# A change to a kernel

A Trainium2 kernel in Tile for eight cores. Each change is traced through the code before it is run; then its result is given, and at the end why.

## The reference

~~~python
import numpy as np
import jax
import jax.numpy as jnp
def _softmax(x, axis=-1):
    return jax.nn.softmax(x, axis=axis)
def _gelu(x):
    return jax.nn.gelu(x, approximate=True)
def _silu(x):
    return jax.nn.silu(x)
def _sigmoid(x):
    return jax.nn.sigmoid(x)
def _layernorm(x, axis=-1, eps=1e-05):
    m = jnp.mean(x, axis=axis, keepdims=True)
    v = jnp.var(x, axis=axis, keepdims=True)
    return (x - m) / jnp.sqrt(v + eps)
def _scatter_add(tgt, idx, src, axis=0):
    return tgt.at[idx].add(src)
def _segment_sum(src, seg, n):
    return jax.ops.segment_sum(src, seg, n)
kernel_name = 'mk_xattn_ffn_d1_seqx_r8_e41e6f'
def setup_float32(seed: int=0):
    np.random.seed(seed)
    _w = jnp.asarray
    def _rec_inputs():
        import jax
        import jax.numpy as jnp
        _rk = jax.random.key(0)
        x = 7.22e-05 + 1 * jax.random.normal(jax.random.fold_in(_rk, 1), (32, 64, 256), jnp.float32)
        _lenS = 64 - jax.random.randint(jax.random.fold_in(_rk, 7), (32,), 0, max(1, 64 // 4) + 1, jnp.int32)
        _lenS2 = 64 - jax.random.randint(jax.random.fold_in(_rk, 8), (32,), 0, max(1, 64 // 4) + 1, jnp.int32)
        _ctx_2048P = jax.random.normal(jax.random.fold_in(_rk, 11), (32, 16, 256), jnp.float32)
        _ctx_2048c = jax.random.dirichlet(jax.random.fold_in(_rk, 511), 0.3 * jnp.ones((16,), jnp.float32), (32, 64))
        _ctx_2048t = jnp.einsum('bsk,bkd->bsd', _ctx_2048c, _ctx_2048P)
        _ctx_2048t = _ctx_2048t * jax.lax.rsqrt(jnp.mean(jnp.square(_ctx_2048t)) + 1e-12) * 0.953939
        ctx_2048 = 4.13588e-05 + 0.999923 * (_ctx_2048t + 0.3 * jax.random.normal(jax.random.fold_in(_rk, 611), (32, 64, 256), jnp.float32))
        return (x, ctx_2048)
    x, ctx_2048 = _rec_inputs()
    def _L0_xattn_setup():
        import jax, jax.numpy as jnp
        import numpy as np
        N_HEAD = 8
        key = jax.random.key(0)
        k1, k2, k3 = jax.random.split(key, 3)
        b, d, m = (4, 128, 256)
        c, n = (128, 256)
        q = jax.random.normal(k1, (b, d, m), dtype=jnp.float32)
        k = jax.random.normal(k2, (d // d * b, d, n), dtype=jnp.float32).reshape(b, d, n)
        v = jax.random.normal(k3, (b, c, n), dtype=jnp.float32)
        return {'q': q, 'k': k, 'v': v}
    _L0_xattn_all = _L0_xattn_setup()
    _L0_xattn_in = {k: v for k, v in _L0_xattn_all.items() if k in ()}
    del _L0_xattn_all
    def _L0_ffn_setup():
        import jax, jax.numpy as jnp
        import numpy as np
        NUM_EXPERTS = 8
        TOP_K = 2
        EMB = 256
        MLP = 512
        B, S = (4, 128)
        key = jax.random.key(0)
        ks = jax.random.split(key, 5)
        scale_x = 1.0
        return {'x': jax.random.normal(ks[0], (B, S, EMB), dtype=jnp.float32), 'gate_kernel': jax.random.normal(ks[1], (EMB, NUM_EXPERTS), dtype=jnp.float32) / np.sqrt(EMB), 'w0_kernel': jax.random.normal(ks[2], (NUM_EXPERTS, EMB, MLP), dtype=jnp.float32) / np.sqrt(EMB), 'w1_kernel': jax.random.normal(ks[3], (NUM_EXPERTS, EMB, MLP), dtype=jnp.float32) / np.sqrt(EMB), 'wo_kernel': jax.random.normal(ks[4], (NUM_EXPERTS, MLP, EMB), dtype=jnp.float32) / np.sqrt(MLP)}
    _L0_ffn_all = _L0_ffn_setup()
    _L0_ffn_in = {k: v for k, v in _L0_ffn_all.items() if k in ('gate_kernel', 'w0_kernel', 'w1_kernel', 'wo_kernel')}
    del _L0_ffn_all
    return {'x': x, 'ctx_2048': ctx_2048, 'L0_ffn_gate_kernel': _L0_ffn_in['gate_kernel'], 'L0_ffn_w0_kernel': _L0_ffn_in['w0_kernel'], 'L0_ffn_w1_kernel': _L0_ffn_in['w1_kernel'], 'L0_ffn_wo_kernel': _L0_ffn_in['wo_kernel']}
def reference_float32(x, ctx_2048, L0_ffn_gate_kernel, L0_ffn_w0_kernel, L0_ffn_w1_kernel, L0_ffn_wo_kernel):
    import jax
    import jax.numpy as jnp
    def _L0_xattn_ref(q, k, v):
        import jax, jax.numpy as jnp
        import numpy as np
        N_HEAD = 8
        b, d, m = q.shape
        c = v.shape[1]
        h = N_HEAD
        qh = q.reshape(b * h, d // h, m)
        kh = k.reshape(b * h, d // h, -1)
        vh = v.reshape(b * h, c // h, -1)
        scale = 1.0 / jnp.sqrt(jnp.asarray(d // h, dtype=q.dtype))
        qk = jnp.einsum('bdm,bdn->bmn', qh, kh) * scale
        sm = jax.nn.softmax(qk, axis=-1)
        ret = jnp.einsum('bmn,bcn->bcm', sm, vh)
        return ret.reshape(b, c, m)
    def _L0_ffn_ref(x, gate_kernel, w0_kernel, w1_kernel, wo_kernel):
        import jax, jax.numpy as jnp
        import numpy as np
        NUM_EXPERTS = 8
        TOP_K = 2
        EMB = 256
        MLP = 512
        B, S = (4, 128)
        gate_logits = jnp.einsum('bsd,de->bse', x, gate_kernel)
        top_k_weights, top_k_indices = jax.lax.top_k(gate_logits, TOP_K)
        top_k_weights = jax.nn.softmax(top_k_weights.astype(jnp.float32), axis=-1).astype(x.dtype)
        one_hot = jax.nn.one_hot(top_k_indices, NUM_EXPERTS, dtype=x.dtype)
        combine = jnp.einsum('bsk,bske->bse', top_k_weights, one_hot)
        h0 = jnp.einsum('bsd,edm->bsem', x, w0_kernel)
        h1 = jnp.einsum('bsd,edm->bsem', x, w1_kernel)
        inter = jax.nn.silu(h0) * h1
        out = jnp.einsum('bse,bsem,emd->bsd', combine, inter, wo_kernel)
        return out
    x = x + _L0_xattn_ref(_layernorm(x, axis=-1), ctx_2048, ctx_2048)
    x = x + _L0_ffn_ref(_layernorm(x, axis=-1), L0_ffn_gate_kernel, L0_ffn_w0_kernel, L0_ffn_w1_kernel, L0_ffn_wo_kernel)
    return x
_drawn_inputs = setup_float32
def setup_float32(seed=0):
    import zlib
    import numpy as np
    out = dict(_drawn_inputs(seed))
    spreads = {}
    factors = {}
    for name, (base, spread) in spreads.items():
        noise = np.random.default_rng([zlib.crc32(name.encode()), seed]).standard_normal(out[name].shape)
        drawn = base * np.exp(spread * noise) if base else spread * noise
        out[name] = jnp.asarray(drawn.astype(out[name].dtype))
    for name, factor in factors.items():
        out[name] = (out[name] * factor).astype(out[name].dtype)
    return out
def setup_inputs():
    return {k: jnp.asarray(v).astype(jnp.bfloat16) for k, v in setup_float32(0).items()}
def reference(**inputs):
    out = reference_float32(**{k: v.astype(jnp.float32) for k, v in inputs.items()})
    return jax.tree.map(lambda v: v.astype(jnp.bfloat16), out)
~~~

## The kernel

This version passes the check below.

~~~python
import numpy as np
from concourse import mybir, bass
ACT = mybir.ActivationFunctionType
ALU = mybir.AluOpType
BF = mybir.dt.bfloat16
F32 = mybir.dt.float32
I32 = mybir.dt.int32
NE, D, M = 8, 256, 512
NT, NH, C = 2, 16, 64
NWARM = 8
def input_shard_spec():
    m = ("core_a", "core_b", "hbm")
    return {"x": (m, None, None), "ctx_2048": (m, None, None)}
def _consts():
    p = np.arange(128)
    ident = np.eye(128)
    tri = (p[:, None] < p[None, :]).astype(np.float32) - 256.0 * np.eye(128)
    hm = (p[:, None] // 8 == np.arange(NH)[None, :]).astype(np.float32)
    iota = np.broadcast_to(np.arange(C) - 256.0, (128, C))
    ones = np.full((128, 128), 1.0 / D)
    return hm, np.concatenate([ident, tri, iota, ones], axis=1)
def kernel(tc, ins, outs):
    nc = tc.nc
    x, ctx = ins["x"], ins["ctx_2048"]
    gate, w0, w1, wo = (ins["L0_ffn_" + n + "_kernel"] for n in ("gate", "w0", "w1", "wo"))
    out = outs[0]
    import ml_dtypes
    hm_np, k_np = _consts()
    kd = nc.inline_tensor(k_np.astype(ml_dtypes.bfloat16), name="kconst")
    hd = nc.inline_tensor(hm_np.astype(np.float32), name="kheads")
    KW = k_np.shape[1]
    ENG = mybir.EngineType
    with tc.tile_pool(name="cst", bufs=1) as cst, tc.tile_pool(name="wts", bufs=1) as wts, \
            tc.tile_pool(name="act", bufs=1) as act, tc.tile_pool(name="pt", bufs=4) as ptp, \
            tc.tile_pool(name="ps", bufs=3, space=bass.MemoryType.PSUM) as ps, \
            tc.tile_pool(name="po", bufs=1, space=bass.MemoryType.PSUM) as po, \
            tc.tile_pool(name="pm", bufs=1, space=bass.MemoryType.PSUM) as pm:
        xs = act.tile([128, NT, 256], BF, name="xs")
        cs = act.tile([128, NT, 256], BF, name="cs")
        kc = cst.tile([128, KW], BF, name="kc")
        hm = cst.tile([128, NH], F32, name="hm")
        gb = wts.tile([128, 2, NE], BF, name="gb")
        xv = x[:, :, :].flatten_outer_dims().rearrange("(t p) d -> p t d", t=NT)
        cv = ctx[:, :, :].flatten_outer_dims().rearrange("(t p) d -> p t d", t=NT)
        nc.sync.dma_start(out=xs[:, 0], in_=xv[:, 0])
        nc.scalar.dma_start(out=cs[:], in_=cv)
        nc.sync.dma_start(out=hm[:], in_=hd[:, :])
        nc.sync.dma_start(out=xs[:, 1], in_=xv[:, 1])
        nc.sync.dma_start(out=kc[:], in_=kd[:, :])
        nc.sync.dma_start(out=gb[:], in_=gate[:, :].rearrange("(k p) e -> p k e", p=128))
        ident, tri = kc[:, 0:128], kc[:, 128:256]
        iota, ones = kc[:, 256:256 + C], kc[:, 256 + C:384 + C]
        w0s, w1s, wos = [], [], []
        for e in range(NE):
            a = wts.tile([128, 2, M], BF, name=f"w0_{e}")
            b = wts.tile([128, 2, M], BF, name=f"w1_{e}")
            c = wts.tile([128, 4, D], BF, name=f"wo_{e}")
            nc.sync.dma_start(out=a[:], in_=w0[e].rearrange("(k p) m -> p k m", p=128))
            nc.sync.dma_start(out=b[:], in_=w1[e].rearrange("(k p) m -> p k m", p=128))
            nc.sync.dma_start(out=c[:], in_=wo[e].rearrange("(k p) d -> p k d", p=128))
            w0s.append(a), w1s.append(b), wos.append(c)
        warm = cst.tile([128, 512], BF, name="warm")
        e0 = cst.tile([128, 2], F32, name="e0")
        eps = cst.tile([128, 1], F32, name="eps")
        q = act.tile([128, NT, 256], BF, name="q")
        kms = [[act.tile([128, 256], BF, name=f"km{t}_{h}") for h in range(NH)] for t in range(NT)]
        vT = [act.tile([128, 2, NH, 9], BF, name=f"vT{t}") for t in range(NT)]
        xT = [act.tile([128, 2, 128], BF, name=f"xT{t}") for t in range(NT)]
        gh = wts.tile([128, 2, NE], BF, name="gh")
        gl = wts.tile([128, 2, NE], BF, name="gl")
        mv = [act.tile([128, 2], F32, name=f"mv{t}") for t in range(NT)]
        rs = [act.tile([128, 1], F32, name=f"rs{t}") for t in range(NT)]
        x1 = [act.tile([128, 256], F32, name=f"x1_{t}") for t in range(NT)]
        xg = [[act.tile([128, NE, C], BF, name=f"xg{t}{c}") for c in range(2)] for t in range(NT)]
        DT = [act.tile([128, 4, 128], BF, name=f"DT{t}") for t in range(NT)]
        mine = [act.tile([128, 256], BF, name=f"mine{t}") for t in range(NT)]
        every = [act.tile([128, 8, 256], BF, name=f"every{t}") for t in range(NT)]
        V, A, G, PE = nc.vector, nc.scalar, nc.gpsimd, nc.tensor
        def stats(src, dst, tag):
            st = act.tile([128, 6], F32, name="st" + tag)
            V.bn_stats(st[:], src)
            yield
            V.bn_aggr(dst, st[:])
        def rsqrt_steps(dst, var, tag):
            v = act.tile([128, 1], F32, name="v" + tag)
            y = act.tile([128, 1], F32, name="y" + tag)
            z = act.tile([128, 1], F32, name="z" + tag)
            a = act.tile([128, 1], F32, name="a" + tag)
            b = act.tile([128, 1], F32, name="b" + tag)
            V.tensor_scalar(v[:], var, 1e-5, 256.0, ALU.add, ALU.mult)
            yield
            V.tensor_scalar(y[:].bitcast(I32), v[:].bitcast(I32), -0.5, float(0x5F3759DF), ALU.mult, ALU.add)
            yield
            V.scalar_tensor_tensor(a[:], y[:], v[:], y[:], ALU.mult, ALU.mult)
            yield
            V.scalar_tensor_tensor(z[:], a[:], -3.0, y[:], ALU.add, ALU.mult)
            yield
            V.scalar_tensor_tensor(b[:], z[:], v[:], z[:], ALU.mult, ALU.mult)
            yield
            V.scalar_tensor_tensor(dst, b[:], -12.0, z[:], ALU.add, ALU.mult)
        def mkq(t):
            V.tensor_scalar(q[:, t], xs[:, t], mv[t][:, 0:1], rs[t][:], ALU.subtract, ALU.mult)
        def mkkm(t, h, eng=V):
            eng.tensor_scalar_mul(kms[t][h][:], cs[:, t, :], hm[:, h:h + 1])
        def mkT(src, tag):
            tp = (pm if tag == "m" else po).tile([128, NT, 2, 128], BF, name="tp", tag=tag)
            for t in range(NT):
                for c in range(2):
                    PE.transpose(tp[:, t, c, :], src[:, t, c * 128:(c + 1) * 128], ident)
            return tp
        def cpv(tp, t):
            V.tensor_copy(vT[t][:, :, :, 0:8], tp[:, t].rearrange("p c (h e) -> p c h e", e=8))
        def mkgate():
            gm = pm.tile([128, NE], F32, name="gm", tag="m")
            gf = wts.tile([128, 2, NE], F32, name="gf")
            for c in range(2):
                PE.matmul(gm[:], ones, gb[:, c, :], start=c == 0, stop=c == 1)
            V.tensor_tensor(gf[:], gb[:], gm[:].unsqueeze(1).broadcast_to([128, 2, NE]), ALU.subtract)
            V.tensor_copy(gh[:], gf[:])
            V.tensor_tensor(gl[:], gf[:], gh[:], ALU.subtract)
        class Chain:
            def __init__(self, t, ops):
                self.t, self.ops = t, ops
                self.it = self.run()
            def step(self, n=1):
                for _ in range(n):
                    next(self.it, None)
            def run(self):
                t, ops = self.t, self.ops
                rc = act.tile([128, 2, NH], F32, name=f"rc{t}")
                on = act.tile([128, 2, NH, 8], BF, name=f"on{t}")
                V.reciprocal(rc[:], ops[:, :, :, 8])
                V.tensor_tensor(on[:], ops[:, :, :, 0:8],
                                rc[:].unsqueeze(3).broadcast_to([128, 2, NH, 8]), ALU.mult)
                onf = on[:].rearrange("p c h e -> p c (h e)")
                yield "on"
                tpo = pm.tile([128, 256], BF, name="tpo", tag="m")
                for mc in range(2):
                    PE.transpose(tpo[:, mc * 128:(mc + 1) * 128], onf[:, mc], ident)
                V.tensor_tensor(x1[t][:], tpo[:], xs[:, t], ALU.add)
                lg = pm.tile([128, NE], F32, name="lg", tag="m")
                k = 0
                for src in (xT[t][:], onf):
                    for c in range(2):
                        for g in (gh, gl):
                            PE.matmul(lg[:], src[:, c, :], g[:, c, :], start=k == 0, stop=k == 7)
                            k += 1
                L = act.tile([128, NE], F32, name=f"L{t}")
                mx = act.tile([128, 8], F32, name=f"mx{t}")
                mask = act.tile([128, NE], BF, name=f"mask{t}")
                mv2 = act.tile([128, 2], F32, name=f"mv2{t}")
                rs2 = act.tile([128, 1], F32, name=f"rs2{t}")
                xh = act.tile([128, 256], BF, name=f"xh{t}")
                sg = stats(x1[t][:], mv2[:], f"h{t}")
                next(sg)
                V.tensor_copy(L[:], lg[:])
                next(sg, None)
                V.max(mx[:], L[:])
                rq = rsqrt_steps(rs2[:], mv2[:, 1:2], f"h{t}")
                next(rq)
                V.tensor_scalar(mask[:], L[:], mx[:, 1:2], None, ALU.is_ge)
                next(rq)
                yield "mask"
                pp = pm.tile([128, NE], F32, name="pp", tag="m")
                PE.matmul(pp[:], tri, mask[:], start=True, stop=True)
                next(rq)
                next(rq)
                Dm = act.tile([128, NE, C], BF, name=f"D{t}")
                V.tensor_tensor(Dm[:], iota.unsqueeze(1).broadcast_to([128, NE, C]),
                                pp[:].unsqueeze(2).broadcast_to([128, NE, C]), ALU.is_equal)
                next(rq)
                next(rq, None)
                V.tensor_scalar(xh[:], x1[t][:], mv2[:, 0:1], rs2[:], ALU.subtract, ALU.mult)
                dd = act.tile([128, 1], F32, name=f"dd{t}")
                V.scalar_tensor_tensor(dd[:], mx[:, 0:1], mx[:, 1:2], rs2[:], ALU.subtract, ALU.mult)
                yield "xh"
                xp = ps.tile([128, 2, NE, C], F32, name="xp", tag="s")
                for c in range(2):
                    PE.matmul(xp[:, c].rearrange("p e s -> p (e s)"), xh[:, c * 128:(c + 1) * 128],
                              Dm[:].rearrange("p e s -> p (e s)"), start=True, stop=True)
                if t == 0:
                    V.tensor_copy(xg[t][0][:], xp[:, 0])
                else:
                    A.copy(xg[t][0][:], xp[:, 0])
                V.tensor_copy(xg[t][1][:], xp[:, 1])
                yield "xg"
                th = act.tile([128, 1], F32, name=f"th{t}")
                A.activation(th[:], dd[:], ACT.Tanh, scale=0.5)
                c2 = act.tile([128, 1], F32, name=f"c2{t}")
                cw = act.tile([128, NE], F32, name=f"cw{t}")
                V.tensor_scalar(c2[:], th[:], -0.5, 0.5, ALU.mult, ALU.add)
                V.tensor_scalar(cw[:], L[:], mx[:, 0:1], th[:], ALU.is_ge, ALU.mult)
                cwb = act.tile([128, NE], BF, name=f"cwb{t}")
                V.tensor_scalar(cwb[:], cw[:], c2[:], None, ALU.add)
                Dw = act.tile([128, NE, C], BF, name=f"Dw{t}")
                V.tensor_tensor(Dw[:], Dm[:], cwb[:].unsqueeze(2).broadcast_to([128, NE, C]), ALU.mult)
                yield "dw"
                dt_ = pm.tile([128, 4, 128], BF, name="dt_", tag="m")
                for k in range(4):
                    PE.transpose(dt_[:, k], Dw[:, 2 * k:2 * k + 2, :].rearrange("p e s -> p (e s)"), ident)
                A.copy(DT[t][:], dt_[:])
                yield "dt"
        class Moe:
            def __init__(self, t):
                self.t = t
                self.hp, self.its = {}, {}
                self.ysb = [act.tile([128, 256], BF, name=f"ysb{t}{k}") for k in range(4)]
                self.acc = None
            def h(self, k, mcs=range(4)):
                t = self.t
                if k not in self.hp:
                    self.hp[k] = ps.tile([128, 2, 4, 2, C], F32, name="hp", tag="s")
                for wi, ws in ((0, w0s), (1, w1s)):
                    for j in range(2):
                        e = 2 * k + j
                        for mc in mcs:
                            for c in range(2):
                                PE.matmul(self.hp[k][:, wi, mc, j, :], ws[e][:, c, mc * 128:(mc + 1) * 128],
                                          xg[t][c][:, e, :], start=c == 0, stop=c == 1)
            def g(self, k, mcs=range(4)):
                lo, hi = mcs[0], mcs[-1] + 1
                if k not in self.its:
                    self.its[k] = [None] * 4
                si = ptp.tile([128, 4, 2, C], BF, name="si")
                it = ptp.tile([128, 4, 2, C], BF, name="it")
                A.activation(si[:, lo:hi], self.hp[k][:, 0, lo:hi], ACT.Silu)
                V.tensor_tensor(it[:, lo:hi], si[:, lo:hi], self.hp[k][:, 1, lo:hi], ALU.mult)
                for mc in mcs:
                    self.its[k][mc] = it
            def y(self, k, mcs=range(4)):
                if mcs[0] == 0:
                    self.yp = ps.tile([128, 256], F32, name="yp", tag="s")
                for mc in mcs:
                    for j in range(2):
                        PE.matmul(self.yp[j * 64:(j + 1) * 64, :], self.its[k][mc][:, mc, j, :],
                                  wos[2 * k + j][:, mc, :], start=mc == 0, stop=mc == 3)
                if mcs[-1] == 3:
                    A.copy(self.ysb[k][:], self.yp[:])
            def s(self, k):
                if self.acc is None:
                    self.acc = po.tile([128, 256], F32, name="acc", tag="o")
                PE.matmul(self.acc[:], DT[self.t][:, k, :], self.ysb[k][:], start=k == 0, stop=k == 3)
            def fin(self):
                V.tensor_tensor(mine[self.t][:], x1[self.t][:], self.acc[:], ALU.add)
        ops_t, pts = {}, {}
        def S(i):
            t, g = divmod(i, 8)
            sp = ps.tile([128, 2, 2, 256], F32, name="sp", tag="s")
            for j in range(2):
                h = 2 * g + j
                for c in range(2):
                    PE.matmul(sp[:, j, c, :], kms[t][h][:, c * 128:(c + 1) * 128], q[:, t, :],
                              start=True, stop=True)
            pt = ptp.tile([128, 2, 2, 256], BF, name="pt")
            A.activation(pt[:], sp[:], ACT.Exp, scale=8.0 ** -0.5)
            pts[i] = pt
        def AV(i):
            t, g = divmod(i, 8)
            if g == 0:
                ops_t[t] = po.tile([128, 2, NH, 9], F32, name="ops", tag="o")
            for j in range(2):
                h = 2 * g + j
                for mc in range(2):
                    for c in range(2):
                        PE.matmul(ops_t[t][:, mc, h, :], pts[i][:, j, c, mc * 128:(mc + 1) * 128],
                                  vT[t][:, c, h, :], start=c == 0, stop=c == 1)
        with tc.collective(replica_groups=[list(range(8))], shared_outs=[e[:] for e in every], sems=2) as cc:
            with tc.manual_schedule(engines={ENG.PE, ENG.Activation, ENG.DVE}):
                V.memset(warm[:], 0.0)
                V.memset(e0[:], 1.0)
                V.memset(eps[:], 1e-5)
                G.memset(vT[0][:], 1.0)
                G.memset(vT[1][:], 1.0)
                A.activation(e0[:, 0:1], e0[:, 1:2], ACT.Sqrt)
                wp = pm.tile([128, 512], F32, name="wp", tag="m")
                for i in range(NWARM):
                    PE.matmul(wp[:], warm[:, 0:128], warm[:], start=True, stop=True)
                s0 = stats(xs[:, 0], mv[0][:], "q0")
                next(s0), next(s0, None)
                A.activation(rs[0][:], mv[0][:, 1:2], ACT.Sqrt, bias=eps[:])
                A.activation(e0[:, 0:1], e0[:, 1:2], ACT.Exp)
                tv = mkT(cs, "m")
                tx = mkT(xs, "o")
                mkkm(0, 0)
                V.reciprocal(rs[0][:], rs[0][:])
                mkkm(0, 1)
                mkq(0)
                s1 = stats(xs[:, 1], mv[1][:], "q1")
                mkkm(0, 2), mkkm(0, 3)
                cpv(tv, 0)
                for h in range(8, 16):
                    mkkm(1, h, G)
                S(0)
                S(1)
                V.tensor_copy(xT[0][:], tx[:, 0])
                V.tensor_copy(xT[1][:], tx[:, 1])
                next(s1)
                mkkm(0, 4)
                next(s1, None)
                mkkm(0, 5)
                cpv(tv, 1)
                r1 = rsqrt_steps(rs[1][:], mv[1][:, 1:2], "q1")
                for h in range(6, 16):
                    mkkm(0, h)
                    next(r1, None)
                mkq(1)
                for i in range(2, 5):
                    S(i)
                    AV(i - 2)
                mkgate()
                for h in range(8):
                    mkkm(1, h)
                for i in range(5, 10):
                    S(i)
                    AV(i - 2)
                c0 = Chain(0, ops_t[0])
                m0, m1 = Moe(0), Moe(1)
                c0.step()
                S(10)
                AV(8)
                S(11)
                c0.step()
                AV(9)
                S(12)
                AV(10)
                c0.step()
                S(13)
                AV(11)
                S(14)
                AV(12)
                c0.step()
                S(15)
                AV(13)
                A.activation(e0[:, 0:1], e0[:, 1:2], ACT.Silu)
                c0.step()
                m0.h(0)
                AV(14)
                AV(15)
                c1 = Chain(1, ops_t[1])
                c1.step()
                m0.h(1)
                m0.g(0)
                c1.step()
                c0.step()
                m0.h(2)
                m0.y(0)
                m0.g(1)
                c1.step()
                m0.h(3)
                m0.y(1)
                m0.s(0)
                c1.step()
                m0.g(2)
                m0.y(2)
                m0.s(1)
                m0.g(3)
                c1.step()
                m1.h(0)
                m0.y(3)
                m0.s(2)
                c1.step()
                m1.g(0)
                m1.h(1)
                m0.s(3)
                m0.fin()
                m1.g(1)
                m1.y(0)
                m1.h(2)
                m1.g(2)
                m1.y(1)
                m1.s(0)
                m1.h(3, [0, 1])
                m1.g(3, [0, 1])
                m1.h(3, [2, 3])
                m1.g(3, [2, 3])
                m1.y(2)
                m1.s(1)
                m1.y(3, [0, 1])
                m1.s(2)
                m1.y(3, [2, 3])
                m1.s(3)
                m1.fin()
            ov = out[:, :, :].flatten_outer_dims().rearrange("(r t p) d -> p t r d", t=NT, p=128)
            for t in range(NT):
                cc.remote_dma_broadcast_einops(every[t][:], mine[t][:], remote_sem=cc.sems[t],
                                               repeat="R P F -> S P R F")
            for t in range(NT):
                cc.wait_inc(cc.sems[t], 16, acquire=[every[t][:]])
                nc.sync.dma_start(out=ov[:, t], in_=every[t][:])
~~~

## The check

Each version is built for the chip and then run in the instruction-level simulator with its race detector on. The run must end, and the outputs must be finite and agree with the reference within bounds. A version can fail by a data race, a semaphore race, a deadlock, NaN or inf, wrong values, a read of memory that it has not written, or a refusal by the build. The simulator fills memory that was never written with NaN and refuses most reads of bytes that still belong to an earlier tile. Tile gives a tile its slot at its first write; tiles of one tag take their slots in the order in which the code first writes them, while other ready work may be reordered; a deadlock over slots is found when the kernel is built. The race detector takes semaphore waits and drains, with what follows from them, as order. Queue order serves between TensorE's matmuls and transposes, except in the row-tile case below; on another engine it does not order a compute instruction's write after an earlier compute instruction's read, whatever the distance. It also counts as data races, when nothing orders them, two engines on one PSUM bank and 32-partition quadrant, reads included; two matmuls from different row tiles of one tiling mode into one bank and quadrant; and two Pool instructions in which different Q7 cores both read or both write the same 16 partitions, the cores being counted from each operand's start partition. A wait on an engine's compute instruction covers its earlier compute instructions. Most reads of SBUF or PSUM bytes last written under another tensor's name are refused, padding included.

## Change 1, to the kernel above

~~~diff
--- before.py
+++ after.py
@@ -70,7 +70,7 @@
         gl = wts.tile([128, 2, NE], BF, name="gl")
         mv = [act.tile([128, 2], F32, name=f"mv{t}") for t in range(NT)]
         rs = [act.tile([128, 1], F32, name=f"rs{t}") for t in range(NT)]
-        x1 = [act.tile([128, 256], F32, name=f"x1_{t}") for t in range(NT)]
+        x1 = act.tile([128, 256], F32, name="x1_0")
         xg = [[act.tile([128, NE, C], BF, name=f"xg{t}{c}") for c in range(2)] for t in range(NT)]
         DT = [act.tile([128, 4, 128], BF, name=f"DT{t}") for t in range(NT)]
         mine = [act.tile([128, 256], BF, name=f"mine{t}") for t in range(NT)]
@@ -121,127 +121,166 @@
         class Chain:
             def __init__(self, t, ops):
                 self.t, self.ops = t, ops
-                self.it = self.run()
-            def step(self, n=1):
-                for _ in range(n):
-                    next(self.it, None)
-            def run(self):
+            def norm(self):
                 t, ops = self.t, self.ops
                 rc = act.tile([128, 2, NH], F32, name=f"rc{t}")
                 on = act.tile([128, 2, NH, 8], BF, name=f"on{t}")
                 V.reciprocal(rc[:], ops[:, :, :, 8])
                 V.tensor_tensor(on[:], ops[:, :, :, 0:8],
                                 rc[:].unsqueeze(3).broadcast_to([128, 2, NH, 8]), ALU.mult)
-                onf = on[:].rearrange("p c h e -> p c (h e)")
-                yield "on"
-                tpo = pm.tile([128, 256], BF, name="tpo", tag="m")
+                self.onf = on[:].rearrange("p c h e -> p c (h e)")
+            def resid(self):
+                t = self.t
+                if t == 1:
+                    self.acc = po.tile([128, 256], F32, name="acc1", tag="o")
+                    tgt = self.acc
+                else:
+                    tgt = pm.tile([128, 256], F32, name="xps", tag="m")
                 for mc in range(2):
-                    PE.transpose(tpo[:, mc * 128:(mc + 1) * 128], onf[:, mc], ident)
-                V.tensor_tensor(x1[t][:], tpo[:], xs[:, t], ALU.add)
-                lg = pm.tile([128, NE], F32, name="lg", tag="m")
+                    o = tgt[:, mc * 128:(mc + 1) * 128]
+                    PE.matmul(o, xT[t][:, mc], ident, start=True, stop=False)
+                    PE.matmul(o, self.onf[:, mc], ident, start=False, stop=True)
+                if t == 0:
+                    V.tensor_copy(x1[:], tgt[:])
+                    self.x1 = x1[:]
+                else:
+                    self.x1 = tgt[:]
+            def logit(self):
+                t = self.t
+                self.lg = pm.tile([128, NE], F32, name="lg", tag="m")
                 k = 0
-                for src in (xT[t][:], onf):
+                for src in (xT[t][:], self.onf):
                     for c in range(2):
                         for g in (gh, gl):
-                            PE.matmul(lg[:], src[:, c, :], g[:, c, :], start=k == 0, stop=k == 7)
+                            PE.matmul(self.lg[:], src[:, c, :], g[:, c, :], start=k == 0, stop=k == 7)
                             k += 1
-                L = act.tile([128, NE], F32, name=f"L{t}")
-                mx = act.tile([128, 8], F32, name=f"mx{t}")
-                mask = act.tile([128, NE], BF, name=f"mask{t}")
-                mv2 = act.tile([128, 2], F32, name=f"mv2{t}")
-                rs2 = act.tile([128, 1], F32, name=f"rs2{t}")
-                xh = act.tile([128, 256], BF, name=f"xh{t}")
-                sg = stats(x1[t][:], mv2[:], f"h{t}")
+            def top2(self):
+                t = self.t
+                self.L = act.tile([128, NE], F32, name=f"L{t}")
+                self.mx = act.tile([128, 8], F32, name=f"mx{t}")
+                self.mask = act.tile([128, NE], BF, name=f"mask{t}")
+                self.mv2 = act.tile([128, 2], F32, name=f"mv2{t}")
+                self.rs2 = act.tile([128, 1], F32, name=f"rs2{t}")
+                sg = stats(self.x1, self.mv2[:], f"h{t}")
                 next(sg)
-                V.tensor_copy(L[:], lg[:])
+                V.tensor_copy(self.L[:], self.lg[:])
                 next(sg, None)
-                V.max(mx[:], L[:])
-                rq = rsqrt_steps(rs2[:], mv2[:, 1:2], f"h{t}")
-                next(rq)
-                V.tensor_scalar(mask[:], L[:], mx[:, 1:2], None, ALU.is_ge)
-                next(rq)
-                yield "mask"
-                pp = pm.tile([128, NE], F32, name="pp", tag="m")
-                PE.matmul(pp[:], tri, mask[:], start=True, stop=True)
-                next(rq)
-                next(rq)
-                Dm = act.tile([128, NE, C], BF, name=f"D{t}")
-                V.tensor_tensor(Dm[:], iota.unsqueeze(1).broadcast_to([128, NE, C]),
-                                pp[:].unsqueeze(2).broadcast_to([128, NE, C]), ALU.is_equal)
-                next(rq)
-                next(rq, None)
-                V.tensor_scalar(xh[:], x1[t][:], mv2[:, 0:1], rs2[:], ALU.subtract, ALU.mult)
-                dd = act.tile([128, 1], F32, name=f"dd{t}")
-                V.scalar_tensor_tensor(dd[:], mx[:, 0:1], mx[:, 1:2], rs2[:], ALU.subtract, ALU.mult)
-                yield "xh"
+                V.max(self.mx[:], self.L[:])
+                self.rq = rsqrt_steps(self.rs2[:], self.mv2[:, 1:2], f"h{t}")
+                next(self.rq)
+                V.tensor_scalar(self.mask[:], self.L[:], self.mx[:, 1:2], None, ALU.is_ge)
+                next(self.rq)
+            def rank(self):
+                self.pp = pm.tile([128, NE], F32, name="pp", tag="m")
+                PE.matmul(self.pp[:], tri, self.mask[:], start=True, stop=True)
+            def onehot(self):
+                t = self.t
+                next(self.rq)
+                self.Dm = act.tile([128, NE, C], BF, name=f"D{t}")
+                V.tensor_tensor(self.Dm[:], iota.unsqueeze(1).broadcast_to([128, NE, C]),
+                                self.pp[:].unsqueeze(2).broadcast_to([128, NE, C]), ALU.is_equal)
+                next(self.rq)
+            def xhat(self):
+                t = self.t
+                next(self.rq)
+                next(self.rq, None)
+                self.xh = act.tile([128, 256], BF, name=f"xh{t}")
+                V.tensor_scalar(self.xh[:], self.x1, self.mv2[:, 0:1], self.rs2[:], ALU.subtract, ALU.mult)
+                self.dd = act.tile([128, 1], F32, name=f"dd{t}")
+                V.scalar_tensor_tensor(self.dd[:], self.mx[:, 0:1], self.mx[:, 1:2], self.rs2[:],
+                                       ALU.subtract, ALU.mult)
+            def gather(self):
+                t = self.t
                 xp = ps.tile([128, 2, NE, C], F32, name="xp", tag="s")
                 for c in range(2):
-                    PE.matmul(xp[:, c].rearrange("p e s -> p (e s)"), xh[:, c * 128:(c + 1) * 128],
-                              Dm[:].rearrange("p e s -> p (e s)"), start=True, stop=True)
+                    PE.matmul(xp[:, c].rearrange("p e s -> p (e s)"), self.xh[:, c * 128:(c + 1) * 128],
+                              self.Dm[:].rearrange("p e s -> p (e s)"), start=True, stop=True)
                 if t == 0:
                     V.tensor_copy(xg[t][0][:], xp[:, 0])
                 else:
                     A.copy(xg[t][0][:], xp[:, 0])
                 V.tensor_copy(xg[t][1][:], xp[:, 1])
-                yield "xg"
+            def weight(self):
+                t = self.t
                 th = act.tile([128, 1], F32, name=f"th{t}")
-                A.activation(th[:], dd[:], ACT.Tanh, scale=0.5)
+                A.activation(th[:], self.dd[:], ACT.Tanh, scale=0.5)
+                self.th = th
+            def weight2(self):
+                t, th = self.t, self.th
                 c2 = act.tile([128, 1], F32, name=f"c2{t}")
                 cw = act.tile([128, NE], F32, name=f"cw{t}")
                 V.tensor_scalar(c2[:], th[:], -0.5, 0.5, ALU.mult, ALU.add)
-                V.tensor_scalar(cw[:], L[:], mx[:, 0:1], th[:], ALU.is_ge, ALU.mult)
+                V.tensor_scalar(cw[:], self.L[:], self.mx[:, 0:1], th[:], ALU.is_ge, ALU.mult)
                 cwb = act.tile([128, NE], BF, name=f"cwb{t}")
                 V.tensor_scalar(cwb[:], cw[:], c2[:], None, ALU.add)
-                Dw = act.tile([128, NE, C], BF, name=f"Dw{t}")
-                V.tensor_tensor(Dw[:], Dm[:], cwb[:].unsqueeze(2).broadcast_to([128, NE, C]), ALU.mult)
-                yield "dw"
+                self.Dw = act.tile([128, NE, C], BF, name=f"Dw{t}")
+                V.tensor_tensor(self.Dw[:], self.Dm[:], cwb[:].unsqueeze(2).broadcast_to([128, NE, C]), ALU.mult)
+            def dtr(self):
+                t = self.t
                 dt_ = pm.tile([128, 4, 128], BF, name="dt_", tag="m")
                 for k in range(4):
-                    PE.transpose(dt_[:, k], Dw[:, 2 * k:2 * k + 2, :].rearrange("p e s -> p (e s)"), ident)
+                    PE.transpose(dt_[:, k], self.Dw[:, 2 * k:2 * k + 2, :].rearrange("p e s -> p (e s)"), ident)
                 A.copy(DT[t][:], dt_[:])
-                yield "dt"
         class Moe:
             def __init__(self, t):
                 self.t = t
                 self.hp, self.its = {}, {}
                 self.ysb = [act.tile([128, 256], BF, name=f"ysb{t}{k}") for k in range(4)]
-                self.acc = None
-            def h(self, k, mcs=range(4)):
+                self.acc = self.post = None
+            def h(self, k, hs=(0, 1)):
                 t = self.t
                 if k not in self.hp:
-                    self.hp[k] = ps.tile([128, 2, 4, 2, C], F32, name="hp", tag="s")
-                for wi, ws in ((0, w0s), (1, w1s)):
-                    for j in range(2):
-                        e = 2 * k + j
-                        for mc in mcs:
-                            for c in range(2):
-                                PE.matmul(self.hp[k][:, wi, mc, j, :], ws[e][:, c, mc * 128:(mc + 1) * 128],
-                                          xg[t][c][:, e, :], start=c == 0, stop=c == 1)
-            def g(self, k, mcs=range(4)):
-                lo, hi = mcs[0], mcs[-1] + 1
-                if k not in self.its:
-                    self.its[k] = [None] * 4
-                si = ptp.tile([128, 4, 2, C], BF, name="si")
-                it = ptp.tile([128, 4, 2, C], BF, name="it")
-                A.activation(si[:, lo:hi], self.hp[k][:, 0, lo:hi], ACT.Silu)
-                V.tensor_tensor(it[:, lo:hi], si[:, lo:hi], self.hp[k][:, 1, lo:hi], ALU.mult)
-                for mc in mcs:
-                    self.its[k][mc] = it
-            def y(self, k, mcs=range(4)):
-                if mcs[0] == 0:
-                    self.yp = ps.tile([128, 256], F32, name="yp", tag="s")
-                for mc in mcs:
-                    for j in range(2):
-                        PE.matmul(self.yp[j * 64:(j + 1) * 64, :], self.its[k][mc][:, mc, j, :],
-                                  wos[2 * k + j][:, mc, :], start=mc == 0, stop=mc == 3)
-                if mcs[-1] == 3:
-                    A.copy(self.ysb[k][:], self.yp[:])
+                    self.hp[k] = ps.tile([128, 2, 2, 2, 2, C], F32, name="hp", tag="s")
+                for b in hs:
+                    for wi, ws in ((0, w0s), (1, w1s)):
+                        for j in range(2):
+                            e = 2 * k + j
+                            for mm in range(2):
+                                mc = 2 * b + mm
+                                for c in range(2):
+                                    PE.matmul(self.hp[k][:, b, wi, mm, j, :], ws[e][:, c, mc * 128:(mc + 1) * 128],
+                                              xg[t][c][:, e, :], start=c == 0, stop=c == 1)
+            def gs(self, k, hs=(0, 1)):
+                self.its.setdefault(k, {})
+                si = ptp.tile([128, 2, 2, 2, C], BF, name="si")
+                lo, hi = hs[0], hs[-1] + 1
+                A.activation(si[:, lo:hi], self.hp[k][:, lo:hi, 0], ACT.Silu)
+                for b in hs:
+                    self.its[k][b] = (si, None)
+            def gm(self, k, hs=(0, 1)):
+                si = self.its[k][hs[0]][0]
+                it = ptp.tile([128, 2, 2, 2, C], BF, name="it")
+                lo, hi = hs[0], hs[-1] + 1
+                V.tensor_tensor(it[:, lo:hi], si[:, lo:hi], self.hp[k][:, lo:hi, 1], ALU.mult)
+                for b in hs:
+                    self.its[k][b] = (si, it)
+            def g(self, k, hs=(0, 1)):
+                self.gs(k, hs)
+                self.gm(k, hs)
+            def y(self, k, hs=(0, 1)):
+                if self.post is None:
+                    self.post = ps.tile([128, 2, 512], F32, name="post", tag="s")
+                yp = self.post[:, 0, 0:256]
+                for b in hs:
+                    for mm in range(2):
+                        mc = 2 * b + mm
+                        for j in range(2):
+                            PE.matmul(yp[j * 64:(j + 1) * 64, :], self.its[k][b][1][:, b, mm, j, :],
+                                      wos[2 * k + j][:, mc, :], start=mc == 0, stop=mc == 3)
+                if hs[-1] == 1:
+                    A.copy(self.ysb[k][:], yp)
             def s(self, k):
+                first = False
                 if self.acc is None:
-                    self.acc = po.tile([128, 256], F32, name="acc", tag="o")
-                PE.matmul(self.acc[:], DT[self.t][:, k, :], self.ysb[k][:], start=k == 0, stop=k == 3)
+                    first = True
+                    self.acc = self.post[:, 1, 0:256] if self.t == 0 else ch1.acc[:]
+                PE.matmul(self.acc, DT[self.t][:, k, :], self.ysb[k][:], start=first and self.t == 0, stop=k == 3,
+                          skip_group_check=self.t == 1)
             def fin(self):
-                V.tensor_tensor(mine[self.t][:], x1[self.t][:], self.acc[:], ALU.add)
+                if self.t == 0:
+                    V.tensor_tensor(mine[0][:], x1[:], self.acc, ALU.add)
+                else:
+                    V.tensor_copy(mine[1][:], self.acc)
         ops_t, pts = {}, {}
         def S(i):
             t, g = divmod(i, 8)
@@ -313,71 +352,86 @@
                 for i in range(5, 10):
                     S(i)
                     AV(i - 2)
-                c0 = Chain(0, ops_t[0])
+                ch0 = Chain(0, ops_t[0])
                 m0, m1 = Moe(0), Moe(1)
-                c0.step()
+                ch0.norm()
                 S(10)
                 AV(8)
+                ch0.resid()
                 S(11)
-                c0.step()
                 AV(9)
+                ch0.logit()
+                ch0.top2()
                 S(12)
+                ch0.rank()
+                ch0.onehot()
                 AV(10)
-                c0.step()
+                ch0.xhat()
                 S(13)
                 AV(11)
                 S(14)
                 AV(12)
-                c0.step()
+                ch0.gather()
+                ch0.weight()
+                ch0.weight2()
                 S(15)
                 AV(13)
                 A.activation(e0[:, 0:1], e0[:, 1:2], ACT.Silu)
-                c0.step()
+                AV(14)
                 m0.h(0)
-                AV(14)
                 AV(15)
-                c1 = Chain(1, ops_t[1])
-                c1.step()
+                ch1 = Chain(1, ops_t[1])
+                ch1.norm()
+                m0.gs(0)
                 m0.h(1)
-                m0.g(0)
-                c1.step()
-                c0.step()
+                ch1.resid()
+                ch1.logit()
                 m0.h(2)
+                m0.gs(1)
+                ch1.top2()
+                m0.gm(0)
+                ch1.rank()
+                ch0.dtr()
                 m0.y(0)
-                m0.g(1)
-                c1.step()
+                ch1.onehot()
+                m0.gm(1)
+                ch1.xhat()
+                m0.gs(2)
                 m0.h(3)
+                m0.s(0)
                 m0.y(1)
-                m0.s(0)
-                c1.step()
-                m0.g(2)
+                m0.gm(2)
+                ch1.gather()
+                m0.gs(3)
+                ch1.weight()
+                m0.s(1)
                 m0.y(2)
-                m0.s(1)
-                m0.g(3)
-                c1.step()
+                m0.gm(3)
+                ch1.weight2()
                 m1.h(0)
+                m0.s(2)
                 m0.y(3)
-                m0.s(2)
-                c1.step()
-                m1.g(0)
-                m1.h(1)
+                m1.gs(0)
+                m1.gm(0)
                 m0.s(3)
                 m0.fin()
+                ch1.dtr()
+                m1.h(1)
                 m1.g(1)
                 m1.y(0)
                 m1.h(2)
                 m1.g(2)
+                m1.s(0)
                 m1.y(1)
-                m1.s(0)
-                m1.h(3, [0, 1])
-                m1.g(3, [0, 1])
-                m1.h(3, [2, 3])
-                m1.g(3, [2, 3])
+                m1.h(3, [0])
+                m1.g(3, [0])
+                m1.h(3, [1])
+                m1.g(3, [1])
+                m1.s(1)
                 m1.y(2)
-                m1.s(1)
-                m1.y(3, [0, 1])
                 m1.s(2)
-                m1.y(3, [2, 3])
+                m1.y(3, [0])
+                m1.y(3, [1])
                 m1.s(3)
                 m1.fin()
             ov = out[:, :, :].flatten_outer_dims().rearrange("(r t p) d -> p t r d", t=NT, p=128)
~~~

### Trace

1. Hunks in order. (a) `x1` shrinks from two F32 SBUF tiles to one. (b) `Chain` becomes methods: `resid` builds x + attention with matmuls, into `xps` (pm, tag "m") for t=0 and into `acc1` (po, tag "o") for t=1. Later methods take `self.x1`, which is PSUM for t=1. (c) `Moe`: `hp` becomes [128,2,2,2,2,C]; `g` splits into `gs`/`gm`; `post` [128,2,512] F32 (tag "s") holds yp in its first half and, for t=0, the accumulator in its second; for t=1 `s` accumulates onto `ch1.acc` with `skip_group_check`; `fin` for t=1 is a plain copy. (d) The schedule is reordered.

2. PSUM space. `hp` is 1024 F32 per partition, 4 KiB, as are `sp` and `post`. Three slots of two banks make 6; po and pm take one each; 8 in all. `post[:, 0]` is 512 F32, exactly one bank, so yp and the t=0 accumulator lie in different banks. `acc1` at 1 KiB fits one bank.

3. Do the "s" slots run dry? After S(15) the first writes run hp0, hp1, hp2, post0, hp3, xp1, then tile 1's hp0, hp1, post1, hp2, hp3. At `m0.h(2)` three are live. `m0.y(0)` opens post0 after `m0.gm(0)`, the last reader of hp0. `m0.h(3)` follows `m0.gm(1)`; `ch1.gather()` follows `m0.gm(2)`; `m1.h(0)` finds xp1 and hp3 read. post0 ends at `m0.fin()`, before `m1.h(1)`. post1 then stays, with the other two slots alternating between hp tiles whose `g` precedes the next need. No first write needs a reader queued behind it on its own engine.

4. The "m" slot (one buffer): xps, lg0, pp0, lg1, pp1, dt_0, dt_1. `ch0.resid` copies xps to `x1` before `logit`. A suspicious spot is `ch1.rank()` followed at once by `ch0.dtr()`: dt_ needs pp1's slot, but pp1 is read in the later `ch1.onehot()`. On PE the order is rank matmul, dtr transposes, y(0). On DVE it is `gm(0)`, then onehot. Onehot needs only the rank matmul, which PE issues before the transposes; `gm(0)` needs `gs(0)` and hp0, both earlier. PE therefore stalls until onehot is done, with no cycle between engines. Slot order in the tag is still pp1, dt_0. It closes, provided the engines' orders are kept separately per engine.

5. The "o" slot: ops1 is read by `ch1.norm()` before `ch1.resid()` first writes acc1, and acc1 stays to the end. ops0 is read by `ch0.norm()` before AV(8). Closed.

6. Are the new reads legal? For t=1, `bn_stats` and the `xh` `tensor_scalar` read one PSUM tensor; the other operands are [P,1] SBUF values. `m0.fin` reads SBUF `x1` and PSUM acc, one PSUM input. `V.tensor_copy(mine[1][:], self.acc)` writes bf16 to SBUF. Matmul operands are bf16 in SBUF, and `xT` is written early by the two copies. All legal.

7. Is the residual itself right? `PE.matmul(o, xT[t][:, mc], ident, start=True, stop=False)` gives xT.T = x for columns mc*128 on; `PE.matmul(o, self.onf[:, mc], ident, start=False, stop=True)` adds the transposed attention. Within one half, the start sets bits and the second matmul adds. The values in acc1, columns 0-255, are right after `resid`, so stats and xh of tile 1 are right.

8. What do the written-bits look like after `resid` for t=1? mc=0, start: bits of the whole bank cleared on the four quadrants, set on columns 0-127; the second adds there. mc=1, start on columns 128-255: the Trainium skill's PSUM page says a `first_mm` matmul clears the bits, not the data, of the whole 2 KiB bank over the quadrants it writes. So the bits of columns 0-127 go clear while their data stays; columns 128-255 get set, and the mc=1 second matmul adds there. Final state: columns 0-127 clear, columns 128-255 set.

9. Does anything set those bits again before `m1.s(0)`? acc1's bank belongs to po alone, and between `ch1.resid()` and `m1.s(0)` only DVE reads it. lg1, pp1 and dt_ go to pm; gather, h and y go to ps. Nothing sets them.

10. Now `m1.s(0)`: `self.acc` is None, so `first=True` and `self.acc = ch1.acc[:]`; then `start=first and self.t == 0` is False. The matmul covers 256 columns without `first_mm`. Where the bit is set (128-255) it adds to x1; where it is clear (0-127) it overwrites. The tile 1 residual in columns 0-127 is lost there. `s(1)`, `s(2)`, `s(3)` then add onto the overwritten values. `skip_group_check=self.t == 1` asks for the group check to be skipped, so no such refusal is expected.

11. Is the residual restored later? `fin` for t=1 is only `V.tensor_copy(mine[1][:], self.acc)`. The old addition of `x1[t]` is gone for t=1. Thus `mine[1]`, columns 0-127, holds the FFN output alone, without x plus attention, whose entries are of order 1. The result is finite and far off. `every[1]` carries it to `out`.

12. The t=0 path: `xps` is copied out as data, so cleared bits do not matter there. The accumulator in `post[:, 1]` starts with start=True at k=0, over all 256 columns at once, and `fin` adds SBUF `x1`. Right. For yp, j=0 and j=1 write partitions 0-63 and 64-127, separate quadrants; each starts its own at mc==0.

13. Remaining indices. `m1.g(3,[0])` then `g(3,[1])` store separate `its[3][b]`, and y reads `[1][:, b, mm, j, :]`, each written by its own `gm`. Live `it` tiles stay at most four: at the end they are those of k=2, 3a, 3b. `m1.s(k)` always follows `m1.y(k)`, and `m1.s(0)` follows `ch1.dtr()`, which fills DT[1]. No unwritten read. Cross-engine bank uses are ordered by dependencies, ACT on yp and PE on the accumulator being in separate banks.

14. Weighing. The lost residual of step 10 occurs on every schedule, since PE writes keep issue order. The slot stall of step 4 is only a remote possibility as a build failure. Nothing found gives NaN or a race. The forecast is that the run should end with finite but wrong values in half the columns of each core's second tile.

Verdict before the run: it gives wrong values (chance of passing: 4 in 100).

### Result

The version gave wrong values.

~~~text
AssertionError: relative error 4.757379e-01 > 2e-2
assert 0.47573793703125894 < 0.02
~~~

## Trying a fix

Steps 8, 10 and 11 found it: in `ch1.resid()` the second `start=True` leaves columns 0-127 of `acc1` unmarked, so `m1.s(0)` overwrites them. The relative error 0.4757 against 2e-2 fits that lost residual. One start over all 256 columns must open the bank.

~~~diff
--- before.py
+++ after.py
@@ -137,8 +137,9 @@
                 else:
                     tgt = pm.tile([128, 256], F32, name="xps", tag="m")
+                PE.matmul(tgt[:], warm[:, 0:128], warm[:, 0:256], start=True, stop=False)
                 for mc in range(2):
                     o = tgt[:, mc * 128:(mc + 1) * 128]
-                    PE.matmul(o, xT[t][:, mc], ident, start=True, stop=False)
-                    PE.matmul(o, self.onf[:, mc], ident, start=False, stop=True)
+                    PE.matmul(o, self.onf[:, mc], ident, start=False, stop=False)
+                PE.matmul(tgt[:], ident, xs[:, t], start=False, stop=True)
                 if t == 0:
                     V.tensor_copy(x1[:], tgt[:])
~~~

A zero product from `warm` marks all 256 columns, the two attention halves add, and `ident` times `xs[:, t]` adds x over the full width, so `m1.s(0)` accumulates everywhere. The matmul count stays four, and no tile or slot changes. The group opens and closes over one range; the risk left is a group check that dislikes half-width members, or a fault in the later accumulation hidden so far. Chance of passing: 88 in 100.

The patched version passed the check.

The run confirms that the residual returns once every column of `acc1` is marked; the patched version was not run on a chip. The patch cures the fault and keeps the change, giving up only `xT` as the residual's source. "One start over all 256 columns must open the bank" is too strong: a start on the first half alone, with none on the second, leaves the same bits, so the rule does not need the `warm` product.

## Why change 1 failed

The Trainium skill's PSUM page gives the rule: a start clears the written-bits of the whole 2 KiB bank in its quadrants, and a matmul without start overwrites where a bit is clear. Before the change `s(0)` opened its own accumulator over full width and `fin` added `x1` from SBUF. A chip would give the same wrong numbers without an error, since the page measured this rule on trn2; not run there.

The trace in hindsight. Steps 8 to 10 decided it, and step 11 rightly shows no later addition.

Step 3 holds: its list begins after S(15), and `ch0.gather()`, which writes xp0, stands before S(15) in the schedule.

Step 13 holds too: `m1.y(1)`, the reader of k=1's `it` tile, comes before `m1.h(3, [0])` on PE, and 3a is computed from what that call writes.

Step 4's "provided" rested on a guess about the build; the patched version keeps that order and passes, so the doubt closes.

To carry over. When an accumulator is seeded by several start matmuls into column ranges of one bank in the same quadrants and a later matmul without start adds across them, track which columns' written-bits survive the last start.
